# A change to a kernel

A Trainium2 kernel in Tile. Each change is traced through the code before it is run; then its result is given, and at the end why.

## The inputs

From the reference program:

~~~python
kernel_name = 'mk_gnn_preln_d1_gnn_r8_ce48a6'
_drawn_inputs = setup_inputs
def setup_inputs(seed: int=0):
    np.random.seed(seed)
    _w = jnp.asarray
    def _rec_inputs():
        import jax
        import jax.numpy as jnp
        _gk = jax.random.key(seed)
        x = -0.000202 + 1 * jax.random.normal(jax.random.fold_in(_gk, 1), (12500, 128), jnp.float32)
        src = jax.random.randint(jax.random.fold_in(_gk, 2), (400000,), 0, 12500, jnp.int32)
        dst = jax.random.randint(jax.random.fold_in(_gk, 3), (400000,), 0, 12500, jnp.int32)
        _o = jnp.argsort(dst, stable=True)
        src = src[_o]
        dst = dst[_o]
        edge_attr_32 = 0.000196303 + 1.00016 * jax.random.normal(jax.random.fold_in(_gk, 11), (400000, 32), jnp.float32)
        return (x, src, dst, edge_attr_32)
    x, src, dst, edge_attr_32 = _rec_inputs()
    def _L0_gnn_setup():
        import jax, jax.numpy as jnp
        import numpy as np
        N, E = (6250, 100000)
        ND, ED, OD = (128, 32, 128)
        key = jax.random.key(seed)
        ks = jax.random.split(key, 12)
        inp = {'x': jax.random.normal(ks[0], (N, ND), dtype=jnp.float32), 'ei': jax.random.randint(ks[1], (2, E), 0, N, dtype=jnp.int64), 'ea': jax.random.normal(ks[2], (E, ED), dtype=jnp.float32), 'w1': jax.random.normal(ks[3], (2 * ND + ED, OD), dtype=jnp.float32) / np.sqrt(2 * ND + ED), 'b1': jnp.zeros((OD,), dtype=jnp.float32), 'w2': jax.random.normal(ks[4], (OD, OD), dtype=jnp.float32) / np.sqrt(OD), 'b2': jnp.zeros((OD,), dtype=jnp.float32), 'w_ih': jax.random.normal(ks[5], (OD, 3 * ND), dtype=jnp.float32) / np.sqrt(OD), 'b_ih': jnp.zeros((3 * ND,), dtype=jnp.float32), 'w_hh': jax.random.normal(ks[6], (ND, 3 * ND), dtype=jnp.float32) / np.sqrt(ND), 'b_hh': jnp.zeros((3 * ND,), dtype=jnp.float32)}
        return inp
    _L0_gnn_all = _L0_gnn_setup()
    _L0_gnn_in = {k: v for k, v in _L0_gnn_all.items() if k in ('w1', 'b1', 'w2', 'b2', 'w_ih', 'b_ih', 'w_hh', 'b_hh')}
    del _L0_gnn_all
    return {'x': x, 'src': src, 'dst': dst, 'edge_attr_32': edge_attr_32, 'L0_gnn_w1': _L0_gnn_in['w1'], 'L0_gnn_b1': _L0_gnn_in['b1'], 'L0_gnn_w2': _L0_gnn_in['w2'], 'L0_gnn_b2': _L0_gnn_in['b2'], 'L0_gnn_w_ih': _L0_gnn_in['w_ih'], 'L0_gnn_b_ih': _L0_gnn_in['b_ih'], 'L0_gnn_w_hh': _L0_gnn_in['w_hh'], 'L0_gnn_b_hh': _L0_gnn_in['b_hh']}
def setup_inputs(seed=0):
    import zlib
    import numpy as np
    out = dict(_drawn_inputs(seed))
    spreads = {'L0_gnn_b1': (0.0, 0.1),
     'L0_gnn_b2': (0.0, 0.1),
     'L0_gnn_b_ih': (0.0, 0.766),
     'L0_gnn_b_hh': (0.0, 0.8)}
    factors = {}
    for name, (base, spread) in spreads.items():
        noise = np.random.default_rng([zlib.crc32(name.encode()), seed]).standard_normal(out[name].shape)
        drawn = base * np.exp(spread * noise) if base else spread * noise
        out[name] = jnp.asarray(drawn.astype(out[name].dtype))
    for name, factor in factors.items():
        out[name] = (out[name] * factor).astype(out[name].dtype)
    return out
~~~

## The kernel

This version passes the check below.

~~~python
from contextlib import ExitStack
import concourse.bass as bass
import concourse.tile as tile
from concourse import mybir
from concourse._compat import with_exitstack
from concourse.masks import make_identity
F32 = mybir.dt.float32
F16 = mybir.dt.float16
I32 = mybir.dt.int32
I16 = mybir.dt.int16
ET = mybir.EngineType
AF = mybir.ActivationFunctionType
ALU = mybir.AluOpType
AX = mybir.AxisListType
N, E, D, DE = 12500, 400000, 128, 32
T = E // 128
SUP = 20
GRP = 4
GPS = SUP // GRP
SUP0 = T % SUP
NS = T // SUP + 1
W = 128 - DE
LAST = N - W
NT = -(-N // 128)
NFULL = N // 128
BAT = (4,) + (8,) * 11 + (NFULL - 92, 1)
RAW = 16
GBUFS = 18
EARLY = 9
PLACE = 8
STEP = 32
SPREAD = {"act": 24, "dve": 17}
NR = 12672
@with_exitstack
def tile_gnn(ctx: ExitStack, tc: tile.TileContext, x, src, srcT, dstT, eaT, w1, b1, w2T, b2,
             wih, bih, whh, bhh, out):
    nc = tc.nc
    ctx.enter_context(tc.manual_schedule())
    const = ctx.enter_context(tc.tile_pool(name="const", bufs=1))
    gp = ctx.enter_context(tc.tile_pool(name="gp", bufs=GBUFS))
    p2 = ctx.enter_context(tc.tile_pool(name="p2", bufs=2))
    p4 = ctx.enter_context(tc.tile_pool(name="p4", bufs=4))
    p3i = ctx.enter_context(tc.tile_pool(name="p3i", bufs=3))
    early = ExitStack()
    ge = early.enter_context(tc.tile_pool(name="ge", bufs=EARLY, side="right"))
    ps2 = ctx.enter_context(tc.tile_pool(name="ps2", bufs=2, space=bass.MemoryType.PSUM))
    ps1 = ctx.enter_context(tc.tile_pool(name="ps1", bufs=1, space=bass.MemoryType.PSUM))
    dram = ctx.enter_context(tc.tile_pool(name="dram", bufs=1, space=bass.MemoryType.DRAM))
    groups = []
    def tiles(k):
        return (0 if k == 0 else SUP0 + (k - 1) * SUP, SUP0 + k * SUP)
    for k in range(NS):
        t, end = tiles(k)
        while t < end:
            n = min(GRP, end - t)
            groups.append((k, t, n))
            t += n
    NG = len(groups)
    first = {}
    last = {}
    for g, (k, t, n) in enumerate(groups):
        first.setdefault(k, g)
        last[k] = g
    JOBS0 = 2 * EARLY + GBUFS
    mode, order = {}, {}
    for m, n in SPREAD.items():
        order[m] = []
    lo = JOBS0 + 30
    slots = sorted(((i + 0.5) / n, m) for m, n in SPREAD.items() for i in range(n))
    for i, (_, m) in enumerate(slots):
        g = lo + int((i + 0.5) * (NG - 4 - lo) / len(slots))
        mode[g] = m
        order[m].append(g)
    CH = PLACE * SUP
    src_i = {}
    def indices(c):
        if c * CH < T:
            n = min(CH, T - c * CH)
            src_i[c] = p3i.tile([128, CH], I32, name="src_i")
            nc.sync.dma_start(src_i[c][:, :n], srcT[:, c * CH:c * CH + n])
    indices(0)
    NPL = -(-NS // PLACE)
    dst_i = {}
    def dst_tile(c):
        if c >= NPL:
            return
        t0, t1 = tiles(c * PLACE)[0], tiles(min(NS, (c + 1) * PLACE) - 1)[1]
        dst_i[c] = p3i.tile([128, PLACE * SUP], I32, name="dst_i", bufs=2)
        nc.sync.dma_start(dst_i[c][:, :t1 - t0], dstT[:, t0:t1])
    ident = const.tile([128, 128], F32, name="ident")
    make_identity(nc, ident)
    iota = const.tile([128, W], F16, name="iota")
    nc.gpsimd.iota(iota, pattern=[[1, W]], base=0, channel_multiplier=0,
                   allow_small_or_imprecise_dtypes=True)
    A = dram.tile([N, D], F32, name="A")
    stats = [dram.tile([NT * 128, 1], F32, name=f"stats{i}") for i in range(2)]
    S = dram.tile([NR, D + 1], F32, name="S")
    G = {}
    def early_group(g):
        return g < EARLY or EARLY + GBUFS <= g < 2 * EARLY + GBUFS
    taker, rings = {}, {True: [], False: []}
    for g in range(NG):
        if g not in mode:
            ring = rings[early_group(g)]
            size = EARLY if early_group(g) else GBUFS
            taker[g] = ring[-size] if len(ring) >= size else -1
            ring.append(g)
    def gather(g):
        if g >= NG:
            return
        if g in mode:
            return
        k, t0, n = groups[g]
        pool = ge if early_group(g) else gp
        G[g] = pool.tile([128, GRP, D], F32, name="G")
        table = x if g < RAW else A
        for j in range(n):
            c, i = divmod(t0 + j, CH)
            nc.gpsimd.indirect_dma_start(
                out=G[g][:, j, :], out_offset=None, in_=table,
                in_offset=bass.IndirectOffsetOnAxis(ap=src_i[c][:, i:i + 1], axis=0))
    for g in range(RAW):
        gather(g)
    w1a = const.tile([128, D], F32, name="w1a")
    nc.scalar.dma_start(w1a, w1[0:128, :])
    eps = const.tile([128, 1], F32, name="eps")
    nc.vector.memset(eps, 1e-5)
    zero = const.tile([128, 1], F32, name="zero")
    nc.vector.memset(zero, 0.0)
    ones = const.tile([1, 128], F32, name="ones")
    nc.vector.memset(ones, 1.0)
    brow = const.tile([33, 512], F32, name="brow")
    nc.vector.memset(brow, 0.0)
    TOT = [const.tile([128, 2 * W], F32, name=f"TOT{i}") for i in range(2)]
    DEG = [const.tile([33, 2 * W], F32, name=f"DEG{i}") for i in range(2)]
    for i in range(2):
        nc.vector.memset(TOT[i], 0.0)
        nc.vector.memset(DEG[i], 0.0)
        nc.vector.memset(DEG[i][32:33, :W], 1.0)
    def bn(pool, xs, P, n):
        b = pool.tile([128, SUP, 6], F32, name="bn")
        mv = pool.tile([128, SUP, 2], F32, name="mv")
        for j in range(n):
            nc.vector.bn_stats(b[:P, j, :], xs(j))
        for j in range(n):
            nc.vector.bn_aggr(mv[:P, j, :], b[:P, j, :])
        return mv
    def bn_sqrt(pool, mv, P, n):
        s = pool.tile([128, SUP], F32, name="s")
        nc.scalar.activation(s[:P, :n], mv[:P, :n, 1], AF.Sqrt, bias=eps[:P, :])
        return mv, s
    def bn_fin(pool, st, mvs, P, n):
        mv, s = mvs
        y = pool.tile([128, SUP], F32, name="y")
        nc.vector.reciprocal(y[:P, :n], s[:P, :n])
        v = pool.tile([128, SUP], F32, name="v")
        nc.vector.tensor_scalar(v[:P, :n], mv[:P, :n, 1], 1e-5, -0.5, op0=ALU.add, op1=ALU.mult)
        nc.vector.tensor_tensor(v[:P, :n], v[:P, :n], y[:P, :n], op=ALU.mult)
        nc.vector.tensor_tensor(v[:P, :n], v[:P, :n], y[:P, :n], op=ALU.mult)
        nc.vector.scalar_tensor_tensor(st[:P, :n, 0], v[:P, :n], 1.5, y[:P, :n],
                                       op0=ALU.add, op1=ALU.mult)
        nc.vector.scalar_tensor_tensor(st[:P, :n, 1], mv[:P, :n, 0], -1.0, st[:P, :n, 0],
                                       op0=ALU.mult, op1=ALU.mult)
    def relu_norm(o, xi, st):
        nc.scalar.activation(o, xi, AF.Relu, bias=st[:, 1:2], scale=st[:, 0:1])
    st_all = const.tile([128, NT, 2], F32, name="st_all")
    nc.vector.memset(st_all[:, NFULL, :], 0.0)
    hT_all = const.tile([128, N], F32, name="hT_all")
    with tc.tile_pool(name="pp", bufs=3) as pp:
        bats = [(sum(BAT[:b]), n) for b, n in enumerate(BAT)]
        xs = {}
        def PB(b):
            return 128 if bats[b][0] < NFULL else N - NFULL * 128
        def nodes(t, i0, n, P):
            return t[i0 * 128:i0 * 128 + n * P, :].rearrange("(i p) f -> p i f", p=P)
        def load(b):
            if b < len(bats):
                i0, n = bats[b]
                P = PB(b)
                xs[b] = pp.tile([128, 8, D], F32, name="xs", bufs=5)
                nc.sync.dma_start(xs[b][:P, :n, :], nodes(x, i0, n, P))
        mvs, asb, todo = {}, {}, []
        def stat(b):
            if b < len(bats):
                i0, n = bats[b]
                mvs[b] = bn(pp, lambda j: xs[b][:PB(b), j, :], PB(b), n)
        def sqr(b):
            if b < len(bats):
                mvs[b] = bn_sqrt(pp, mvs[b], PB(b), bats[b][1])
        def fin(b):
            if b < len(bats):
                i0, n = bats[b]
                bn_fin(pp, st_all[:, i0:i0 + n, :], mvs.pop(b), PB(b), n)
        def evict():
            b, c, pa = todo.pop(0)
            i0, n = bats[b]
            P, e = PB(b), min(n, c + 4)
            nc.scalar.copy(asb[b][:P, c:e, :], pa[:P, :e - c, :])
            if e == n:
                nc.sync.dma_start(nodes(A, i0, n, P), asb[b][:P, :n, :])
        for b in range(4):
            load(b)
        w1b = const.tile([128, D], F32, name="w1b")
        nc.sync.dma_start(w1b, w1[128:256, :])
        wih_s = const.tile([128, 3 * D], F32, name="wih_s")
        nc.sync.dma_start(wih_s, wih)
        whh_s = const.tile([128, 3 * D], F32, name="whh_s")
        nc.sync.dma_start(whh_s, whh)
        w2T_s = const.tile([128, D], F32, name="w2T_s")
        nc.sync.dma_start(w2T_s, w2T)
        b2_s = const.tile([128, 1], F32, name="b2_s")
        nc.sync.dma_start(b2_s, b2.rearrange("(f o) -> f o", o=1))
        rows = const.tile([1, 6 * D + D], F32, name="rows")
        nc.sync.dma_start(rows[:, 0:384], bih.rearrange("(o f) -> o f", o=1))
        nc.sync.dma_start(rows[:, 384:768], bhh.rearrange("(o f) -> o f", o=1))
        nc.sync.dma_start(rows[:, 768:896], b1.rearrange("(o f) -> o f", o=1))
        RW = []
        for i in range(3):
            r = const.tile([128, D], F32, name=f"RW{i}")
            nc.sync.dma_start(r[W:128, :], w1[256:288, :])
            RW.append(r)
        indices(1)
        base_d = const.tile([1, NS - 1], I32, name="base_d")
        nc.sync.dma_start(base_d, dstT[0:1, SUP0::SUP])
        dst_tile(0)
        stat(0)
        sqr(0)
        fin(0)
        stat(1)
        sqr(1)
        chunks = [(b, c) for b, (i0, n) in enumerate(bats) for c in range(0, n, 4)]
        def mm(q):
            b, c = chunks[q]
            i0, n = bats[b]
            P = PB(b)
            pa = ps2.tile([128, GRP, D], F32, name="pre")
            for j in range(c, min(n, c + 4)):
                n0 = (i0 + j) * 128
                nc.tensor.matmul(pa[:P, j - c, :], hT_all[:, n0:n0 + P], w1a,
                                 start=True, stop=True)
            todo.append((b, c, pa))
        for q, (b, c) in enumerate(chunks):
            i0, n = bats[b]
            P, e = PB(b), min(n, c + 4)
            if c == 0:
                asb[b] = pp.tile([128, 8, D], F32, name="asb", bufs=2)
                stat(b + 2)
                fin(b + 1)
                load(b + 4)
            for j in range(c, e):
                relu_norm(xs[b][:P, j, :], xs[b][:P, j, :], st_all[:P, i0 + j, :])
            pt = ps2.tile([128, 512], F32, name="oh")
            for j in range(c, e):
                nc.tensor.transpose(pt[:, (j - c) * P:(j - c + 1) * P], xs[b][:P, j, :],
                                    ident[:P, :P])
            n0 = (i0 + c) * 128
            nc.vector.tensor_copy(hT_all[:, n0:n0 + (e - c) * P], pt[:, :(e - c) * P])
            if todo:
                evict()
            if q:
                mm(q - 1)
            if e == n:
                sqr(b + 2)
        evict()
        mm(len(chunks) - 1)
        evict()
        pt = ps2.tile([128, 512], F32, name="oh")
        stT = pp.tile([NT, 2, 128], F32, name="stT", bufs=1)
        for i in range(2):
            nc.tensor.transpose(pt[:NT, i * 128:(i + 1) * 128], st_all[:, :, i], ident)
        nc.vector.tensor_copy(stT.rearrange("i c p -> i (c p)"), pt[:NT, :256])
        for i in range(2):
            nc.sync.dma_start(stats[i].rearrange("(i p) o -> i (p o)", p=128), stT[:, i, :])
    p3 = ctx.enter_context(tc.tile_pool(name="p3", bufs=3, reuse_waits="tile"))
    base_f = const.tile([1, NS], F32, name="base_f")
    nc.vector.tensor_copy(base_f[:, 1:], base_d)
    nc.vector.memset(base_f[:, 0:1], 0.0)
    nc.vector.tensor_scalar(base_f, base_f, float(LAST), 0.0, op0=ALU.min, op1=ALU.max)
    base_i = const.tile([1, NS], I32, name="base_i")
    nc.vector.tensor_copy(base_i, base_f)
    base_b = const.tile([128, NS], F32, name="base_b")
    pm = ps1.tile([128, 512], F32, name="misc")
    nc.tensor.matmul(pm[:, :NS], ones, base_f, start=True, stop=True)
    nc.vector.tensor_copy(base_b, pm[:, :NS])
    dloc = const.tile([128, T], F16, name="dloc")
    lim = const.tile([128, 2, NPL], F32, name="lim")
    def place(c):
        if c >= NPL:
            return
        k0, k1 = c * PLACE, min(NS, (c + 1) * PLACE)
        t0, t1 = tiles(k0)[0], tiles(k1 - 1)[1]
        df = p2.tile([128, PLACE * SUP], F32, name="dst_f")
        nc.vector.tensor_copy(df[:, :t1 - t0], dst_i.pop(c)[:, :t1 - t0])
        if k0 == 0:
            nc.vector.tensor_copy(dloc[:, :SUP0], df[:, :SUP0])
        kb = max(k0, 1)
        tb = tiles(kb)[0]
        nc.vector.tensor_tensor(
            dloc[:, tb:t1].rearrange("p (k t) -> p k t", t=SUP),
            df[:, tb - t0:t1 - t0].rearrange("p (k t) -> p k t", t=SUP),
            base_b[:, kb:k1, None].to_broadcast([128, k1 - kb, SUP]), op=ALU.subtract)
        nc.vector.tensor_reduce(lim[:, 0, c:c + 1], dloc[:, t0:t1], AX.X, ALU.max)
        nc.vector.tensor_reduce(lim[:, 1, c:c + 1], dloc[:, t0:t1], AX.X, ALU.min)
    place(0)
    b1b = const.tile([128, D], F32, name="b1b")
    pm = ps1.tile([128, 512], F32, name="nd")
    nc.tensor.matmul(pm[:, :D], ones, rows[:, 768:896], start=True, stop=True)
    nc.vector.tensor_copy(b1b, pm[:, :D])
    w2ih = const.tile([128, 3 * D], F32, name="w2ih")
    delta_r = const.tile([1, NS - 1], F32, name="delta_r")
    delta_c = const.tile([1, NS - 1], F32, name="delta_c")
    delta_i = const.tile([1, NS - 1], I32, name="delta_i")
    def node_setup():
        nc.vector.tensor_tensor(delta_r, base_f[:, 1:], base_f[:, :-1], op=ALU.subtract)
        nc.vector.tensor_scalar(delta_c, delta_r, float(W), 0.0, op0=ALU.min, op1=ALU.max)
        nc.vector.tensor_copy(delta_i, delta_c)
        pm = ps1.tile([128, 512], F32, name="nd")
        nc.tensor.matmul(pm[:, :384], w2T_s, wih_s, start=True, stop=True)
        nc.vector.tensor_copy(w2ih, pm[:, :384])
        pm = ps1.tile([128, 512], F32, name="misc")
        nc.tensor.matmul(pm[0:1, :384], b2_s, wih_s, start=True, stop=True)
        nc.vector.tensor_copy(brow[0:1, :384], pm[0:1, :384])
        nc.vector.tensor_tensor(rows[:, 0:256], rows[:, 0:256], rows[:, 384:640], op=ALU.add)
        nc.vector.tensor_copy(brow[32:33, 0:384], rows[:, 0:384])
        nc.vector.tensor_copy(brow[32:33, 384:512], rows[:, 640:768])
    flag = const.tile([1, 1], I32, name="flag")
    def check_windows():
        m = const.tile([128, 2], F32, name="lim1")
        nc.vector.tensor_reduce(m[:, 0:1], lim[:, 0, :], AX.X, ALU.max)
        nc.vector.tensor_reduce(m[:, 1:2], lim[:, 1, :], AX.X, ALU.min)
        bad = const.tile([128, 2], F32, name="bad")
        nc.vector.tensor_scalar(bad[:, 0:1], m[:, 0:1], float(W - 1), None, op0=ALU.is_gt)
        nc.vector.tensor_scalar(bad[:, 1:2], m[:, 1:2], 0.0, None, op0=ALU.is_lt)
        one = const.tile([128, 1], F32, name="one")
        nc.vector.tensor_tensor(one, bad[:, 0:1], bad[:, 1:2], op=ALU.max)
        pm = ps1.tile([128, 512], F32, name="misc")
        nc.tensor.transpose(pm[0:1, :128], one, ident)
        f = const.tile([1, 4], F32, name="flags")
        nc.vector.tensor_reduce(f[:, 0:1], pm[0:1, :128], AX.X, ALU.max)
        nc.vector.tensor_tensor(delta_r, delta_r, delta_c, op=ALU.not_equal)
        nc.vector.tensor_reduce(f[:, 1:2], delta_r, AX.X, ALU.max)
        nc.vector.tensor_scalar(f[:, 2:3], base_f[:, NS - 1:NS], float(LAST), None,
                                op0=ALU.not_equal)
        nc.vector.tensor_reduce(f[:, 3:4], f[:, 0:3], AX.X, ALU.max)
        nc.vector.tensor_copy(flag, f[:, 3:4])
    Ls, xw, sw, hw, hwT, regs, dcol, OH, RT, HE, SEG = ({} for _ in range(11))
    def fetch(k):
        if k >= NS:
            return
        t0, t1 = tiles(k)
        Ls[k] = p3.tile([128, SUP * 128], F32, name="L", bufs=2)
        nc.sync.dma_start(Ls[k][W:128, :(t1 - t0) * 128], eaT[:, t0 * 128:t1 * 128])
    def fetch_window(k):
        if k >= NS:
            return
        b = nc.sync.value_load(base_i[0:1, k:k + 1], min_val=0, max_val=LAST)
        regs[k] = b
        xw[k] = p4.tile([W, D], F32, name="xw")
        nc.sync.dma_start(xw[k], x[bass.ds(b, W), :])
        sw[k] = p4.tile([W, 2], F32, name="sw")
        for i in range(2):
            nc.sync.dma_start(sw[k][:, i:i + 1], stats[i][bass.ds(b, W), :])
        dcol[k] = p4.tile([W, GPS], F32, name="dcol")
    def window(k):
        if k >= NS:
            return
        hw[k] = p4.tile([W, D], F32, name="hw")
        relu_norm(hw[k], xw[k], sw[k])
        yield
        pm = ps1.tile([128, 512], F32, name="misc")
        nc.tensor.transpose(pm[:, :W], hw[k], ident[:W, :W])
        yield
        hwT[k] = p4.tile([128, W], F32, name="hwT")
        nc.scalar.copy(hwT[k], pm[:, :W])
        yield
        pm = ps1.tile([128, 512], F32, name="misc")
        nc.tensor.matmul(pm[:W, :D], hwT[k], w1b, start=True, stop=True)
        yield
        nc.vector.tensor_tensor(RW[k % 3][:W, :], pm[:W, :D], b1b[:W, :], op=ALU.add)
    def onehot(g):
        if g >= NG:
            return
        k, t0, n = groups[g]
        OH[g] = gp.tile([128, GRP, W], F32, name="OH", bufs=7)
        nc.vector.tensor_tensor(
            OH[g][:, :n, :], dloc[:, t0:t0 + n, None].to_broadcast([128, n, W]),
            iota[:, None, :].to_broadcast([128, n, W]), op=ALU.is_equal)
    def raw_h(g):
        if g < RAW:
            for j in range(groups[g][2]):
                relu_norm(G[g][:, j, :], G[g][:, j, :], HE[g][:, j, :])
    def raw_stats(g):
        if g < RAW:
            n = groups[g][2]
            HE[g] = bn_sqrt(p2, bn(p2, lambda j: G[g][:, j, :], 128, n), 128, n)
    def raw_fin(g):
        if g < RAW:
            n = groups[g][2]
            st = p2.tile([128, GRP, 2], F32, name="st_raw", bufs=4)
            bn_fin(p2, st[:, :n, :], HE[g], 128, n)
            HE[g] = st
    PT, PP = {}, {}
    def flip(g):
        if g >= NG:
            return
        k, t0, n = groups[g]
        PT[g] = ps2.tile([128, 512], F32, name="oh")
        for j in range(n):
            nc.tensor.transpose(PT[g][:W, j * 128:(j + 1) * 128], OH[g][:, j, :], ident)
    def unflip(g):
        if g >= NG:
            return
        k, t0, n = groups[g]
        c0 = (t0 - tiles(k)[0]) * 128
        nc.scalar.activation(Ls[k][:W, c0:c0 + n * 128], PT.pop(g)[:W, :n * 128], AF.Copy,
                             accum_out=dcol[k][:, g - first[k]:g - first[k] + 1])
        if g < RAW:
            pt = ps1.tile([128, 512], F32, name="misc")
            for j in range(n):
                nc.tensor.transpose(pt[:, j * 128:(j + 1) * 128], G[g][:, j, :], ident)
            hT = p3.tile([128, 512], F32, name="hTe", bufs=2)
            nc.vector.tensor_copy(hT[:, :n * 128], pt[:, :n * 128])
            HE[g] = hT
    def pre(g):
        if g >= NG:
            return
        k, t0, n = groups[g]
        c0 = (t0 - tiles(k)[0]) * 128
        PP[g] = ps2.tile([128, GRP, D], F32, name="pre")
        for j in range(n):
            nc.tensor.matmul(PP[g][:, j, :], Ls[k][:, c0 + j * 128:c0 + (j + 1) * 128],
                             RW[k % 3], start=True, stop=g not in HE)
            if g in HE:
                nc.tensor.matmul(PP[g][:, j, :], HE[g][:, j * 128:(j + 1) * 128], w1a,
                                 start=False, stop=True)
    def plus(g):
        if g >= NG or g in HE:
            return
        n = groups[g][2]
        X = p3.tile([128, GRP, D], F32, name="X", bufs=2)
        nc.vector.tensor_tensor(X[:, :n, :], PP[g][:, :n, :], G.pop(g)[:, :n, :], op=ALU.add)
        PP[g] = X
    def relu(g):
        if g >= NG:
            return
        n = groups[g][2]
        RT[g] = p3.tile([128, GRP, D], F32, name="R", bufs=3)
        nc.scalar.activation(RT[g][:, :n, :], PP.pop(g)[:, :n, :], AF.Relu)
        G.pop(g, None)
        HE.pop(g, None)
    def seg(g):
        k, t0, n = groups[g]
        if g == first[k]:
            SEG[k] = ps2.tile([128, 512], F32, name="seg")
        for j in range(n):
            nc.tensor.matmul(SEG[k][:, :W], RT[g][:, j, :], OH[g][:, j, :],
                             start=(g == first[k] and j == 0), stop=(g == last[k] and j == n - 1))
        RT.pop(g)
        OH.pop(g)
    def carry(k, pm):
        cur, prv = TOT[k % 2], TOT[(k + 1) % 2]
        dcur, dprv = DEG[k % 2], DEG[(k + 1) % 2]
        if k == 0:
            nc.vector.tensor_copy(cur[:, :W], SEG[k][:, :W])
            nc.vector.tensor_copy(dcur[0:1, :W], pm[0:1, :W])
        else:
            d = nc.vector.value_load(delta_i[0:1, k - 1:k], min_val=0, max_val=W)
            nc.vector.tensor_tensor(cur[:, :W], SEG[k][:, :W], prv[:, bass.ds(d, W)], op=ALU.add)
            nc.vector.tensor_tensor(dcur[0:1, :W], pm[0:1, :W], dprv[0:1, bass.ds(d, W)],
                                    op=ALU.add)
    def gates_mm(pn, S, dg, hT):
        nc.tensor.matmul(pn[:W, :], dg, brow, start=True, stop=False)
        yield
        nc.tensor.matmul(pn[:W, 0:256], hT, whh_s[:, 0:256], start=False, stop=False)
        nc.tensor.matmul(pn[:W, 384:512], hT, whh_s[:, 256:384], start=False, stop=False)
        yield
        nc.tensor.matmul(pn[:W, 0:384], S, w2ih, start=False, stop=True)
    def gates(pn, h, xi):
        rz = p2.tile([W, 256], F32, name="rz")
        nc.scalar.activation(rz, pn[:W, 0:256], AF.Sigmoid)
        yield
        t = p2.tile([W, D], F32, name="t")
        nc.vector.tensor_tensor(t, rz[:, 0:128], pn[:W, 384:512], op=ALU.mult)
        nc.vector.tensor_tensor(t, t, pn[:W, 256:384], op=ALU.add)
        yield
        nn = p2.tile([W, D], F32, name="nn")
        nc.scalar.activation(nn, t, AF.Tanh)
        yield
        d = p2.tile([W, D], F32, name="d")
        nc.vector.tensor_tensor(d, h, nn, op=ALU.subtract)
        nc.vector.tensor_tensor(d, d, rz[:, 128:256], op=ALU.mult)
        o = p2.tile([W, D], F32, name="o")
        nc.vector.tensor_tensor(o, xi, nn, op=ALU.add)
        nc.vector.tensor_tensor(o, o, d, op=ALU.add)
        yield o
    def node(k):
        ng = last[k] - first[k] + 1
        ds1 = p2.tile([W, 1], F32, name="ds1")
        nc.vector.tensor_reduce(ds1, dcol[k][:, :ng], AX.X, ALU.add)
        pn = ps1.tile([128, 512], F32, name="nd")
        nc.tensor.matmul(pn[0:1, :W], ds1, ident[:W, :W], start=True, stop=True)
        yield
        carry(k, pn)
        yield
        for _ in gates_mm(pn, TOT[k % 2][:, :W], DEG[k % 2][:, :W], hwT[k]):
            yield
        yield
        yield
        for o in gates(pn, hw[k], xw[k]):
            yield
        nc.sync.dma_start(out[bass.ds(regs[k], W), :], o)
    pj = []
    late = ExitStack()
    def one_by_one(m, g):
        k, t0, n = groups[g]
        et = {"act": ET.Activation, "dve": ET.DVE}[m]
        ix = pj[0].tile([1, GRP * 128], I32, name="ix", bufs=1)
        nc.sync.dma_start(ix[:, :n * 128],
                          src[t0 * 128:(t0 + n) * 128].rearrange("(o e) -> o e", o=1))
        yield
        i16 = pj[0].tile([1, GRP * 128], I16, name=f"i16_{m}")
        nc.vector.tensor_copy(i16[:, :n * 128], ix[:, :n * 128])
        HE[g] = pj[0].tile([128, GRP * 128], F32, name=f"HE_{m}")
        for e0 in range(0, n * 128, STEP):
            _, vals = nc.values_load_multi_w_load_instructions(
                i16[0:1, e0:e0 + STEP], engines=[et], min_val=0, max_val=N - 1,
                skip_runtime_bounds_check_because="src holds numbers of nodes")
            for i, v in enumerate(vals):
                e = e0 + i
                if m == "act":
                    nc.scalar.copy(HE[g][:, e:e + 1], hT_all[:, bass.ds(v, 1)])
                else:
                    nc.vector.tensor_tensor(HE[g][:, e:e + 1], hT_all[:, bass.ds(v, 1)],
                                            zero, op=ALU.add)
            yield
    jobs = {}
    for m, gl in order.items():
        start = JOBS0
        for g in gl:
            jobs.setdefault(start, []).append((m, g, g - 4 - start))
            start = g - 4
    live = {}
    PH = 4
    def run_jobs(g, phase):
        if g == JOBS0 and phase == 0:
            early.close()
            pj.append(late.enter_context(tc.tile_pool(name="pj", bufs=2, side="right")))
        if phase == 0:
            for m, q, span in jobs.get(g, ()):
                steps = 2 + groups[q][2] * 128 // STEP
                live[m] = [one_by_one(m, q), g, span, steps, 0]
        for m, job in list(live.items()):
            it, start, span, steps, done = job
            want = -(-steps * ((g - start) * PH + phase + 1) // (span * PH))
            while job[4] < want:
                job[4] += 1
                if next(it, "end") == "end":
                    del live[m]
                    break
    asked = [RAW]
    def gathers(g):
        while asked[0] < NG and (asked[0] in mode or taker[asked[0]] < g):
            gather(asked[0])
            asked[0] += 1
    def run(it):
        for _ in it:
            pass
    gathers(0)
    fetch_window(0)
    fetch(0)
    fetch_window(1)
    fetch(1)
    run(window(0))
    run(window(1))
    for g in range(6):
        if g < 5:
            onehot(g)
        raw_stats(g)
        if g >= 1:
            raw_fin(g - 1)
            raw_h(g - 1)
        if 4 <= g:
            pre(g - 4)
        if 1 <= g < 5:
            flip(g - 1)
        if 2 <= g < 5:
            unflip(g - 2)
    plus(0)
    relu(0)
    nodes_left = []
    windows_left = []
    steps_done = [0]
    for g in range(NG):
        k, t0, n = groups[g]
        j = g - first[k]
        gathers(g)
        if j == 0:
            if k:
                fetch(k + 1)
            fetch_window(k + 2)
            if k:
                windows_left.append(window(k + 1))
                nodes_left.append(node(k - 1))
        if j == 0 and k % PLACE == 1:
            dst_tile(k // PLACE + 1)
            indices(k // PLACE + 2)
        if j == 0 and k % PLACE == 3:
            place(k // PLACE + 1)
        if g == NG - 40:
            check_windows()
        def held(g):
            if g < RAW - 6 and steps_done[0] == 3:
                return False
            steps_done[0] += 1
            return True
        def step(left):
            if next(left[0], "end") == "end":
                left.pop(0)
        def other(phase):
            run_jobs(g, phase)
            if windows_left and phase % 2 == 0:
                step(windows_left)
            if nodes_left and (phase % 2 or len(nodes_left) > 1) and held(g):
                step(nodes_left)
        other(0)
        raw_fin(g + 5)
        raw_stats(g + 6)
        onehot(g + 5)
        flip(g + 4)
        plus(g + 1)
        raw_h(g + 5)
        other(1)
        unflip(g + 3)
        pre(g + 2)
        other(2)
        relu(g + 1)
        seg(g)
        if g == 0:
            node_setup()
        other(3)
    nodes_left.append(node(NS - 1))
    for it in nodes_left:
        for _ in it:
            pass
    late.close()
    fb = ctx.enter_context(tc.tile_pool(name="fb", bufs=1, side="right"))
    def general_setup():
        z = fb.tile([128, 11 * (D + 1)], F32, name="z")
        nc.vector.memset(z, 0.0)
        Sv = S.rearrange("(p r) f -> p (r f)", p=128)
        for i in range(9):
            nc.sync.dma_start(Sv[:, i * 11 * (D + 1):(i + 1) * 11 * (D + 1)], z)
        low = fb.tile([128, 128], F32, name="low")
        nc.gpsimd.iota(low, pattern=[[-1, 128]], base=0, channel_multiplier=1,
                       allow_small_or_imprecise_dtypes=True)
        nc.vector.tensor_scalar(low, low, 0.0, None, op0=ALU.is_gt)
        spare = fb.tile([128, 1], F32, name="spare")
        nc.gpsimd.iota(spare, pattern=[[1, 1]], base=N, channel_multiplier=1,
                       allow_small_or_imprecise_dtypes=True)
        return low, spare
    def rows_of(o, table, idx):
        nc.gpsimd.indirect_dma_start(
            out=o, out_offset=None, in_=table,
            in_offset=bass.IndirectOffsetOnAxis(ap=idx[:, 0:1], axis=0))
    def general_edges(i, low, spare):
        isrc = fb.tile([128, 1], I32, name="isrc")
        nc.sync.dma_start(isrc, srcT[:, bass.ds(i, 1)])
        idst = fb.tile([128, 1], I32, name="idst")
        nc.sync.dma_start(idst, dstT[:, bass.ds(i, 1)])
        ea = fb.tile([128, 128], F32, name="ea")
        nc.sync.dma_start(ea[W:128, :], eaT[:, bass.ds(i * 128, 128)])
        ag = fb.tile([128, D], F32, name="ag")
        rows_of(ag, A, isrc)
        xd = fb.tile([128, D], F32, name="xd")
        rows_of(xd, x, idst)
        sd = [fb.tile([128, 1], F32, name=f"sd{i}") for i in range(2)]
        for i in range(2):
            rows_of(sd[i], stats[i], idst)
        nc.scalar.activation(xd, xd, AF.Relu, bias=sd[1], scale=sd[0])
        pm = ps1.tile([128, 512], F32, name="misc")
        nc.tensor.transpose(pm[:, :D], xd, ident)
        hT = fb.tile([128, D], F32, name="hT")
        nc.vector.tensor_copy(hT, pm[:, :D])
        pn = ps1.tile([128, 512], F32, name="nd")
        nc.tensor.matmul(pn[:, :D], hT, w1b, start=True, stop=False)
        nc.tensor.matmul(pn[:, :D], ea[W:128, :], RW[0][W:128, :], start=False, stop=True)
        R = fb.tile([128, D + 1], F32, name="R1")
        nc.vector.tensor_tensor(ag, ag, b1b, op=ALU.add)
        nc.vector.tensor_tensor(ag, ag, pn[:, :D], op=ALU.add)
        nc.scalar.activation(R[:, :D], ag, AF.Relu)
        nc.vector.memset(R[:, D:D + 1], 1.0)
        df = fb.tile([128, 1], F32, name="df")
        nc.vector.tensor_copy(df, idst)
        dw = fb.tile([128, 128], F32, name="dw")
        nc.vector.tensor_copy(dw, df.to_broadcast([128, 128]))
        pm = ps1.tile([128, 512], F32, name="misc")
        nc.tensor.transpose(pm[:, :128], dw, ident)
        M = fb.tile([128, 128], F32, name="M")
        nc.vector.tensor_tensor(M, pm[:, :128], dw, op=ALU.is_equal)
        pn = ps1.tile([128, 512], F32, name="nd")
        nc.tensor.matmul(pn[:, :D + 1], M, R, start=True, stop=True)
        nc.vector.tensor_tensor(M, M, low, op=ALU.mult)
        cnt = fb.tile([128, 1], F32, name="cnt")
        nc.vector.tensor_reduce(cnt, M, AX.X, ALU.max)
        mv = fb.tile([128, 1], F32, name="mv1")
        nc.vector.tensor_tensor(mv, spare, df, op=ALU.subtract)
        nc.vector.tensor_tensor(mv, mv, cnt, op=ALU.mult)
        nc.vector.tensor_tensor(mv, mv, df, op=ALU.add)
        ito = fb.tile([128, 1], I32, name="ito")
        nc.vector.tensor_copy(ito, mv)
        sg = fb.tile([128, D + 1], F32, name="sg")
        rows_of(sg, S, idst)
        nc.vector.tensor_tensor(sg, sg, pn[:, :D + 1], op=ALU.add)
        nc.gpsimd.indirect_dma_start(
            out=S, out_offset=bass.IndirectOffsetOnAxis(ap=ito[:, 0:1], axis=0),
            in_=sg, in_offset=None)
    def general_nodes(sl):
        xn = fb.tile([W, D], F32, name="xn")
        nc.sync.dma_start(xn, x[sl, :])
        sn = fb.tile([W, 2], F32, name="sn")
        for i in range(2):
            nc.sync.dma_start(sn[:, i:i + 1], stats[i][sl, :])
        Sn = fb.tile([W, D + 1], F32, name="Sn")
        nc.sync.dma_start(Sn, S[sl, :])
        h = fb.tile([W, D], F32, name="hn")
        relu_norm(h, xn, sn)
        pm = ps1.tile([128, 512], F32, name="misc")
        nc.tensor.transpose(pm[:, 0:W], h, ident[:W, :W])
        nc.tensor.transpose(pm[:, 128:128 + W], Sn[:, :D], ident[:W, :W])
        nc.tensor.transpose(pm[0:1, 256:256 + W], Sn[:, D:D + 1], ident[:W, :W])
        hT = fb.tile([128, W], F32, name="hnT")
        nc.vector.tensor_copy(hT, pm[:, 0:W])
        ST = fb.tile([128, W], F32, name="SnT")
        nc.vector.tensor_copy(ST, pm[:, 128:128 + W])
        nc.vector.tensor_copy(DEG[0][0:1, :W], pm[0:1, 256:256 + W])
        pn = ps1.tile([128, 512], F32, name="nd")
        for _ in gates_mm(pn, ST, DEG[0][:, :W], hT):
            pass
        for o in gates(pn, h, xn):
            pass
        nc.sync.dma_start(out[sl, :], o)
    f = nc.values_load(flag[0:1, 0:1], min_val=0, max_val=1)
    with tc.If(f == 1):
        consts = general_setup()
        with tc.For_i(0, T, 1) as i:
            general_edges(i, *consts)
        with tc.For_i(0, N // W, 1) as i:
            general_nodes(bass.ds(i * W, W))
        general_nodes(slice(LAST, N))
_OUTS = [((12500, 128), 'float32')]
def kernel(**inputs):
    import numpy as _np
    import concourse.bacc as _bacc
    import concourse.tile as _tile
    from concourse import mybir as _mybir
    from concourse.bass_utils import run_bass_kernel_spmd as _run
    a = {k: _np.asarray(v) for k, v in inputs.items()}
    ins = {
        "x": a["x"],
        "src": a["src"],
        "srcT": a["src"].reshape(T, 128).T,
        "dstT": a["dst"].reshape(T, 128).T,
        "eaT": a["edge_attr_32"].T,
        "w1": a["L0_gnn_w1"],
        "b1": a["L0_gnn_b1"],
        "w2T": a["L0_gnn_w2"].T,
        "b2": a["L0_gnn_b2"],
        "wih": a["L0_gnn_w_ih"],
        "bih": a["L0_gnn_b_ih"],
        "whh": a["L0_gnn_w_hh"],
        "bhh": a["L0_gnn_b_hh"],
    }
    nc = _bacc.Bacc("TRN2", target_bir_lowering=False, num_devices=1)
    arrays, args = {}, []
    for name, v in ins.items():
        v = _np.ascontiguousarray(v)
        arrays[f"in_{name}"] = v
        args.append(nc.dram_tensor(f"in_{name}", v.shape, _mybir.dt.from_np(v.dtype),
                                   kind="ExternalInput").ap())
    for i, (shape, dtype) in enumerate(_OUTS):
        dt = _mybir.dt.from_np(_np.dtype(dtype))
        args.append(nc.dram_tensor(f"out_{i}", shape, dt, kind="ExternalOutput").ap())
    with _tile.TileContext(nc) as tc:
        tile_gnn(tc, *args)
    r = _run(nc, [arrays], core_ids=[0])
    return r.results[0]["out_0"]
~~~

## The check

Each version is built for the chip and then run in the instruction-level simulator with its race detector on. The run must end, and the outputs must be finite and agree with the reference within bounds. A version can fail by a data race, a semaphore race, a deadlock, NaN or inf, wrong values, a read of memory that it has not written, or a refusal by the build. The simulator fills memory that was never written with NaN and refuses most reads of bytes that still belong to an earlier tile. Tile gives a tile its slot at its first write; tiles of one tag take their slots in the order in which the code first writes them, while other ready work may be reordered; a deadlock over slots is found when the kernel is built.

## Change 1, to the kernel above

~~~diff
--- before.py
+++ after.py
@@ -28,7 +28,8 @@
 GBUFS = 18
 EARLY = 9
 PLACE = 8
-STEP = 32
+LOAD = 16
+STEP = 4
 SPREAD = {"act": 24, "dve": 17}
 NR = 12672
 @with_exitstack
@@ -39,7 +40,7 @@
     const = ctx.enter_context(tc.tile_pool(name="const", bufs=1))
     gp = ctx.enter_context(tc.tile_pool(name="gp", bufs=GBUFS))
     p2 = ctx.enter_context(tc.tile_pool(name="p2", bufs=2))
-    p4 = ctx.enter_context(tc.tile_pool(name="p4", bufs=4))
+    p4 = ctx.enter_context(tc.tile_pool(name="p4", bufs=6))
     p3i = ctx.enter_context(tc.tile_pool(name="p3i", bufs=3))
     early = ExitStack()
     ge = early.enter_context(tc.tile_pool(name="ge", bufs=EARLY, side="right"))
@@ -66,11 +67,13 @@
     for m, n in SPREAD.items():
         order[m] = []
     lo = JOBS0 + 30
-    slots = sorted(((i + 0.5) / n, m) for m, n in SPREAD.items() for i in range(n))
-    for i, (_, m) in enumerate(slots):
-        g = lo + int((i + 0.5) * (NG - 4 - lo) / len(slots))
-        mode[g] = m
-        order[m].append(g)
+    for m, n in SPREAD.items():
+        for i in range(n):
+            g = lo + int((i + 0.5) * (NG - 4 - lo) / n)
+            while g in mode:
+                g += 1
+            mode[g] = m
+            order[m].append(g)
     CH = PLACE * SUP
     src_i = {}
     def indices(c):
@@ -514,16 +517,16 @@
     def one_by_one(m, g):
         k, t0, n = groups[g]
         et = {"act": ET.Activation, "dve": ET.DVE}[m]
-        ix = pj[0].tile([1, GRP * 128], I32, name="ix", bufs=1)
+        ix = pj[0].tile([1, GRP * 128], I32, name=f"ix_{m}", bufs=1)
         nc.sync.dma_start(ix[:, :n * 128],
                           src[t0 * 128:(t0 + n) * 128].rearrange("(o e) -> o e", o=1))
         yield
         i16 = pj[0].tile([1, GRP * 128], I16, name=f"i16_{m}")
         nc.vector.tensor_copy(i16[:, :n * 128], ix[:, :n * 128])
         HE[g] = pj[0].tile([128, GRP * 128], F32, name=f"HE_{m}")
-        for e0 in range(0, n * 128, STEP):
+        for e0 in range(0, n * 128, LOAD):
             _, vals = nc.values_load_multi_w_load_instructions(
-                i16[0:1, e0:e0 + STEP], engines=[et], min_val=0, max_val=N - 1,
+                i16[0:1, e0:e0 + LOAD], engines=[et], min_val=0, max_val=N - 1,
                 skip_runtime_bounds_check_because="src holds numbers of nodes")
             for i, v in enumerate(vals):
                 e = e0 + i
@@ -532,7 +535,8 @@
                 else:
                     nc.vector.tensor_tensor(HE[g][:, e:e + 1], hT_all[:, bass.ds(v, 1)],
                                             zero, op=ALU.add)
-            yield
+                if i % STEP == STEP - 1:
+                    yield
     jobs = {}
     for m, gl in order.items():
         start = JOBS0
~~~

### Trace

1. The hunks, in order.
   - Constants: `STEP` goes from 32 to 4, and `LOAD = 16` is new.
   - `p4` goes from 4 to 6 slots for tags `xw`, `sw`, `dcol`, `hw`, `hwT`.
   - The slot loop now spreads each mode over the groups by itself, with `while g in mode: g += 1`. It touches `mode`, `order` and, through them, `taker` and `jobs`.
   - The tag `ix` becomes `ix_act` and `ix_dve`, one slot each.
   - The index load takes `LOAD` values, and the slice becomes `e0:e0 + LOAD`.
   - The yield moves inside the inner loop, after each fourth copied column.

2. Group numbers. T = 3125, SUP0 = 5, NS = 157. Window 0 has 2 groups and the others 5, so NG = 2 + 156·5 = 782. JOBS0 = 36, lo = 66, and NG - 4 - lo = 712.
   - Act, spacing 29.67: i=0 gives 80, i=3 gives 169, i=20 gives 674, i=23 gives 763.
   - Dve, spacing 41.88: i=0 gives 86, i=2 gives 170, i=14 gives 673, i=16 gives 757.
   - Can two modes claim one group? The closest fractional pairs land on 169/170 and 674/673, which are distinct, and the `while` covers an equal number anyway.
   - Both lists ascend, all groups are at least 66 (never raw or early), and all have n = 4.

3. Does each job finish before its group is used and before its mode's next job replaces `live[m]`? The generator yields once after the `ix` DMA and then 512/4 = 128 times, and one more `next` ends it: 130 calls. `steps = 2 + 512 // 4` is also 130.
   - First act job: start 36, span 80-4-36 = 40. At g=36 phase 0, `want` = ceil(130/160) = 1, and at phase 1 it is 2. At g=75 phase 2 it is ceil(130·159/160) = 130, which reaches "end" and deletes the entry.
   - The next act job starts at 76 with a span of 29 or 30, so some phases take two steps.
   - The last act job ends in g=758 and the last dve job in g=752.
   - `pre(q)` runs in loop q-2, three iterations after the finish, so `g in HE` holds with all 512 columns written.

4. Are all columns written exactly once? `e0` runs 0, 16, ..., 496, i runs 0..15, and e = e0 + i covers 0..511. The last index slice is 496:512 of a 512-element tile. Yields come at i = 3, 7, 11, 15, four per load times 32 loads, which is 128. Every column is filled, and no slice passes the end.

5. Values now live across yields. Could another load overwrite a register whose value is still needed?
   - On the Activation engine the only register work in the loop is the act job. The window loads are on SP.
   - On DVE, `carry` does `nc.vector.value_load(delta_i...)` and may fall between two quarters of a load. The job's values are separate objects and `d` is another, and register allocation belongs to the layer that assigns them by live range.
   - At most 16 job values plus `d` and address work are live on DVE, where the former code had 32 values live after one load. The act and dve values belong to different engines. The pressure falls, so this closes on the counts.

6. The index bytes. `ix_m` is written by `nc.sync.dma_start`, read by `nc.vector.tensor_copy` into `i16_m`, and read from there by the engine's loads. Names below 12500 fit in I16.
   - With one `ix_m` slot, the next job of mode m writes it at its first step. The former copy was traced at that mode's second step, some 29 groups earlier. The SP write therefore waits for a DVE instruction already in the stream, and no cycle forms.
   - Under the former single tag, both jobs starting at g=36 shared one slot; now they do not.
   - Each 16-value slice starts at a multiple of 32 bytes, which meets element alignment.

7. `HE_m` and `i16_m` with two slots. The job for 80 fills one HE slot until g=75, and it is read by PE in loop 78. The job for the next act group (110) takes the other slot at 76. The third job returns to the first slot at about g=106, long after the matmul of loop 78. With adjacent groups 169 and 170, one tile is `HE_act` and the other `HE_dve`, so there is no sharing. Single-column writes to separate tiles are joined to the PE read by tile dependencies.
   - DVE `tensor_tensor` reads `hT_all` and `zero`, both on partition 0 onwards in SBUF, and writes SBUF. The ACT copy is likewise SBUF to SBUF. These operands are unchanged and legal.

8. Gather order. `taker` is recomputed from the new `mode`. A non-mode group that is not early takes the slot of the group 18 places back among such groups, and `gathers(g)` requests it when `taker < g`. `plus(taker)` was traced in loop taker-1, so the last reader precedes the new write. Mode groups are passed over and take no slot. For g=82, with 80 skipped, the taker is 63, so the request falls in loop 64, well before `plus(82)`. Groups around 169/170 shift the taker by two more and are asked for about 20 loops ahead. No deadlock over G slots.

9. `p4` with six slots. `fetch_window(k+2)` creates xw, sw and dcol, `window(k+1)` creates hw and hwT, and `node(k-1)` reads the older ones. That is four windows at most, so six slots only loosen the reuse. `regs` is not a tile, and its lifetime is unchanged.

10. Space per partition. `p4` holds 512 + 32 + 32 + 512 + 384 = 1472 bytes a slot, so two more slots add 2944.
   - const is about 80,100, gp 47,616, p2 9,472, p4 8,832 and p3i 3,200, or about 149,220 on the left.
   - With `pp` (about 32,480) and `ge` (18,432) this is about 200,130. With p3 (34,816) in place of `pp` it is about 202,470.
   - The Trainium skill's SBUF page gives about 208 KiB usable, 212,992 bytes, so some 10 KB remain.
   - `pj` grows to 2·2048 (ix) + 4·1024 (i16) + 4·2048 (HE) = 16,384, below the 18,432 freed by `early.close()`. `fb`, about 13 KB, opens after `late.close()`. PSUM is untouched.

11. The takeover of `ge` bytes at g=36. Its last group is 35, and `plus(35)` is traced in loop 34. `late.enter_context` comes after the close, so the first `ix_act` DMA waits on completed or earlier-traced readers.

12. Weighing. No step yields a fault. The riskiest new access is the use of loaded values after a yield, with a DVE `value_load` in between. It closes because `vals` are consumed before the next `LOAD` and only 16 are live. The job count is closed by `steps = 2 + groups[q][2] * 128 // STEP` matching 130 calls. The forecast is a pass, with a small remainder for how the builder treats values held that long.

Verdict before the run: it passes the check (chance of passing: 88 in 100).

### Result

The version passed the check.

## Why change 1 passed

A near version deadlocked:

~~~text
DeadlockException: Deadlock detected!
Tile xw_56741 (needed by I-56742, InstDMACopy from kernel.py::362) is waiting for a slot of tag 'xw' (without tag= or offset=, a tile's tag is its name) of pool 'p4' (bufs=4); all of that tag's slots are held by xw_54005, xw_54718, xw_55400, xw_56066.
Tile G_57027 (needed by I-57030, InstDMACopy from kernel.py::122) is waiting for a slot of tag 'G' (without tag= or offset=, a tile's tag is its name) of pool 'gp' (bufs=18); all of that tag's slots are held by G_54427, G_54561, G_54694, G_54822, G_54971, G_55107, G_55241, G_55376, G_55676, G_55808, G_55942, G_56042, G_56207, G_56351, G_56524, G_56654, G_56717, G_56883.
[cut]
~~~

From that version to this one:

~~~diff
--- before.py
+++ after.py
@@ -41,5 +41,5 @@
     gp = ctx.enter_context(tc.tile_pool(name="gp", bufs=GBUFS))
     p2 = ctx.enter_context(tc.tile_pool(name="p2", bufs=2))
-    p4 = ctx.enter_context(tc.tile_pool(name="p4", bufs=4))
+    p4 = ctx.enter_context(tc.tile_pool(name="p4", bufs=6))
     p3i = ctx.enter_context(tc.tile_pool(name="p3i", bufs=3))
     early = ExitStack()
~~~

The place at risk is `fetch_window(k + 2)`. After the early hold, the code settles so that node(k-2) has made only 9 of its 11 calls when window k starts. Call 10 holds the last read of `xw[k-2]`, `nc.vector.tensor_tensor(o, xi, nn, op=ALU.add)`. It is traced in phase 0, after the new window's DMA and after `run_jobs`.

With four slots, the `xw[k+2]` DMA on SP needs that read.

An act job with span 29 or 30 now takes `want` = ceil(130/(4·span)) = 2 at its first phase. Its `ix_act` DMA, behind the xw DMA on SP, and the `i16_act` copy on DVE then both precede call 10. The copy waits for the ix DMA, that DMA for xw, and xw for call 10 behind the copy.

This needs a job start on a window start. The first is g=432 (window 87, job for group 466, span 30). Placing the message there is likely, since its tail is cut. It names the xw wait, four holders and a G wait, which likely follows from the stall.

`p4 = ctx.enter_context(tc.tile_pool(name="p4", bufs=6))` makes `xw[k+2]` reuse `xw[k-4]`, whose node finished in window k-2. In the kernel before change 1 a job had 18 calls, so `want` was 1 in phase 0 and call 10 came before the copy. The rule, slots granted at first write on in-order queues, comes from the check's text and the code.

The trace in hindsight. The forecast was right, but no step closed the real risk; step 3 came nearest, noting "some phases take two steps".

Step 9 is false: "four windows at most, so six slots only loosen the reuse". At the start of window k, node(k-2) still owes its last xw read, so windows k-2 to k+2 are live: five.

Step 6: "some 29 groups earlier" holds only for later act jobs; the first act gap is 40 groups, and dve gaps are 46 first, then 41 or 42. Its "no cycle forms" weighed only reuse of ix and missed the SP queue behind xw.

Step 12 is false in naming the loaded values as the riskiest access. The pass settles its doubt about values held across yields for the build and the simulator only; the chip is not run.

To carry over. When a change cuts a paced generator into more calls, recount how many run in its first phase, and check whether a DMA and the engine copy waiting on it now precede the read that frees a slot needed earlier on the same DMA queue.
